# Layer norm, global attention residual and a six-layer windowed attention stack

A Trainium2 kernel in raw Bass, and a series of changes to it. Each change is traced through the code, then its result is given.

The kernel normalises the tokens, runs a global attention whose result is added to a residual that is then stored in DRAM, runs six layers of windowed attention and gated feed-forward, and adds the two results. In `windowed_stack` each engine has its own instruction stream, and `units` walks 6 layers of 8 batch rows, with the feed-forward of the previous row interleaved through `ORDER`. The tensor engine fills three PSUM ring tensors plus `ff`, the Vector and scalar engines drain them, GpSimd adds the rotary halves and raises sums to the power -0.5, and SP shifts value rows from `va` into `vb` by DMA. Order between engines comes only from counting semaphores such as `filled`, `act_read` and `ff_dve_read`. Buffers that must start from fixed values are prepared first, and `const_ready` counts those steps.

## The inputs

The reference program's inputs, by name, type and shape:

~~~text
L0_attn_x: float32 [8, 512, 128]
L0_attn_Wqkv: float32 [384, 128]
L0_attn_bqkv: float32 [384]
L0_attn_Wo: float32 [128, 128]
L0_attn_bo: float32 [128]
L0_ffn_Wqkv: float32 [6, 128, 3072]
L0_ffn_q_scale: float32 [6, 64]
L0_ffn_k_scale: float32 [6, 64]
L0_ffn_Wo: float32 [6, 1024, 128]
L0_ffn_ln_g: float32 [6, 128]
L0_ffn_ln_b: float32 [6, 128]
L0_ffn_W1: float32 [6, 128, 682]
L0_ffn_b1: float32 [6, 682]
L0_ffn_W2: float32 [6, 341, 128]
L0_ffn_b2: float32 [6, 128]
~~~

## The kernel

This version passes the check below. Parts that the changes do not touch are left out, as marked.

~~~python
import numpy as np
import concourse.bass as bass
from concourse import mybir
from contextlib import ExitStack
F32 = mybir.dt.float32
BF16 = mybir.dt.bfloat16
I32 = mybir.dt.int32
ALU = mybir.AluOpType
ACT = mybir.ActivationFunctionType
AX = mybir.AxisListType
P = 128
D = 128
BATCH, SEQ = 8, 512
TOKENS = BATCH * SEQ
TILES = TOKENS // P
HEADS = 16
HD = D // HEADS
CH = SEQ // 32
HPT = P // 32
SLOTS = 64
SHIFT_ROW = 6 * HD
DEPTH, DH, WIN = 6, 64, 32
INNER = HEADS * DH
QCH = INNER // P
DIN = int(D * 4 * 2 / 3)
NJ = 3
JW = (DIN + NJ - 1) // NJ
TPB = SEQ // P
EPS = 1e-5
MASKED = -1.0e30
VA = DH + 1
def layer_norm_and_transpose(nc, io, res, xT, ident):
    with ExitStack() as ctx:
        sb = lambda n, s, d=F32: ctx.enter_context(nc.sbuf_tensor(n, s, d))
        sem = lambda n: ctx.enter_context(nc.semaphore(n))
# ... lines 36 to 41 left out
        ps = [ctx.enter_context(nc.psum_tensor(f"ln_ps{i}", [P, 4 * P], F32)) for i in range(2)]
# ... lines 43 to 47 left out
        def _(sp):
            sp.dma_start(res[:, :, :], io["x"].rearrange("(n p) d -> p n d", p=P)).then_inc(loaded, 16)
            sp.dma_start(ident[:, :], io["ident"]).then_inc(loaded, 16)
            sp.dma_start(bo[:, :], io["bo_rows"]).then_inc(loaded, 16)
        @block.vector
        def _(dve):
            dve.wait_ge(loaded, 48)
            for i in range(TILES):
                nc.vector.bn_stats(stats[:, i, :], res[:, i, :]).then_inc(stats_done, 1)
            for i in range(TILES):
                dve.wait_ge(stats_done, i + 1)
                nc.vector.bn_aggr(agg[:, i, :], stats[:, i, :]).then_inc(agg_done, 1)
            dve.wait_ge(agg_done, TILES)
            nc.vector.tensor_scalar(std[:, :], agg[:, :, 1], EPS, None, ALU.add).then_inc(agg_done, 1)
            dve.wait_ge(std_done, 1)
            nc.vector.reciprocal(rstd[:, :], std[:, :]).then_inc(rstd_done, 1)
            dve.wait_ge(rstd_done, 1)
            for i in range(TILES):
                nc.vector.tensor_scalar(xn[:, i, :], res[:, i, :], agg[:, i, 0:1], rstd[:, i:i + 1],
                                        ALU.subtract, ALU.mult).then_inc(xn_done, 1)
            dve.wait_ge(xn_done, TILES)
            nc.vector.tensor_tensor(res[:, :, :], res[:, :, :],
                                    bo[:, None, :].broadcast_to([P, TILES, D]), ALU.add).then_inc(xn_done, 1)
        @block.scalar
        def _(act):
            act.wait_ge(agg_done, TILES + 1)
            nc.scalar.activation(std[:, :], std[:, :], ACT.Sqrt).then_inc(std_done, 1)
            for b in range(BATCH):
                act.wait_ge(transposed, b + 1)
                nc.scalar.copy(xT[:, b, :], ps[b % 2][:, :]).then_inc(moved, 1)
        @block.tensor
        def _(pe):
            for b in range(BATCH):
                pe.wait_ge(xn_done, TPB * (b + 1))
                if b >= 2:
                    pe.wait_ge(moved, b - 1)
                for t in range(TPB):
                    last = nc.tensor.transpose(ps[b % 2][:, t * P:(t + 1) * P], xn[:, TPB * b + t, :], ident[:, :])
                last.then_inc(transposed, 1)
def global_attention(nc, io, res, xT, ident):
    with ExitStack() as ctx:
        sb = lambda n, s, d=F32: ctx.enter_context(nc.sbuf_tensor(n, s, d))
        sem = lambda n: ctx.enter_context(nc.semaphore(n))
# ... lines 91 to 111 left out
        ps_exp = [ctx.enter_context(nc.psum_tensor(f"at_pe{i}", [P, 2, SEQ], F32)) for i in range(2)]
        ps_max = [ctx.enter_context(nc.psum_tensor(f"at_pm{i}", [P, SEQ], F32)) for i in range(2)]
        ps_o = ctx.enter_context(nc.psum_tensor("at_po", [P, SEQ], F32))
        ps_x = ctx.enter_context(nc.psum_tensor("at_px", [P, SEQ], F32))
# ... lines 116 to 119 left out
        S = {n: sem("at_" + n) for n in names}
        block = ctx.enter_context(nc.Block())
        SCALE = 1.0 / float(np.sqrt(HD))
        def passed(eng):
            eng.sem_inc(S["passed"], 1)
        def groups(eng, front, back):
# ... lines 126 to 132 left out
        def _(sp):
            sp.dma_start(w_qkv[:, :], io["at_wqkvT"]).then_inc(S["loaded"], 16)
            sp.dma_start(w_o[:, :], io["at_woT"]).then_inc(S["loaded"], 16)
            sp.dma_start(bias[:, :], io["at_bias"]).then_inc(S["loaded"], 16)
            def shift(g, par):
                sp.wait_ge(S["m_moved"], g + 1)
                sp.dma_start(qs[par][SHIFT_ROW:SHIFT_ROW + 3, :, :, :].rearrange("p h c t -> p (h c t)")
                             .rearrange("p (r q) -> p r q", q=P),
                             mT[:, :]).then_inc(S["shift_rows"], 16)
                sp.wait_ge(S["shift_rows"], 16 * g + 16)
                passed(sp)
            with sp.Fori(0, TILES // 2) as i:
                shift(2 * i, 0)
                shift(2 * i + 1, 1)
            sp.wait_ge(S["res_done"], TILES)
            sp.dma_start(io["kept"].rearrange("(n p) d -> p n d", p=P), res[:, :, :]).then_inc(S["kept"], 16)
            sp.wait_ge(S["kept"], 16)
        @block.gpsimd
        def _(pool):
            pool.memset(stack[:, :, :, :], 0.0).then_inc(S["cleared"], 1)
            pool.wait_ge(S["cleared"], 1)
            pool.memset(stack[:, 1, :, SHIFT_ROW:SHIFT_ROW + 3], 1.0).then_inc(S["cleared"], 1)
            pool.memset(ks[0][:, :, :, :], 0.0).then_inc(S["cleared"], 1)
            pool.memset(ks[1][:, :, :, :], 0.0).then_inc(S["cleared"], 1)
            pool.memset(qs[0][:, :, :, :], 0.0).then_inc(S["cleared"], 1)
            pool.memset(qs[1][:, :, :, :], 0.0).then_inc(S["cleared"], 1)
            for v in vs:
                pool.memset(v[:, :, :, :], 0.0).then_inc(S["cleared"], 1)
            pool.wait_ge(S["cleared"], 8)
            for v in vs:
                pool.memset(v[:, :, :, HD:HD + 1], 1.0).then_inc(S["cleared"], 1)
            pool.wait_ge(S["cleared"], 10)
            def place(g, *_):
                pool.wait_ge(S["parted"], g + 1)
                pool.wait_ge(S["stack_transposed"], 4 * g)
                passed(pool)
                for side, slot, p in ((0, 0, 0), (0, 1, 0), (0, 2, 1), (0, 3, 0), (0, 4, 1), (0, 5, 2),
                                      (1, 0, 0), (1, 1, 1), (1, 2, 0), (1, 3, 2), (1, 4, 1), (1, 5, 0)):
                    last = nc.gpsimd.tensor_scalar(stack[:, side, :, slot * HD:(slot + 1) * HD],
                                                   part[:, p, side, :, :], 1.0, 0.0, ALU.mult, ALU.add)
                last.then_inc(S["stacked"], 1)
            with pool.Fori(0, TILES) as g:
                place(g)
        @block.vector
        def _(dve):
            dve.wait_ge(S["loaded"], 48)
            nc.vector.tensor_copy(ident16[:, :], ident[:, :]).then_inc(S["ident_done"], 1)
            dve.wait_ge(S["cleared"], 10)
            LINKS = 9
            def front(g, par, gb, parb):
                links = [0]
                def link(ins):
                    links[0] += 1
                    ins.then_inc(S["link"], 1)
                    dve.wait_ge(S["link"], g * LINKS + links[0])
                dve.wait_ge(S["projected"], g + 1)
                nc.vector.tensor_tensor(qkv[:, :, :, :].rearrange("p a c d -> p (a c d)"), ps_x[:, 0:3 * P],
                                        bias[:, :], ALU.add).then_inc(S["biased"], 1)
                dve.wait_ge(S["biased"], g + 1)
                dve.wait_ge(S["stacked"], g)
                link(nc.vector.tensor_copy(part[:, 0], qkv[:, 0:2]))
                link(nc.vector.tensor_tensor(rest[:, :], qkv[:, 0:2], part[:, 0], ALU.subtract))
                link(nc.vector.tensor_copy(part[:, 1], rest[:, :]))
                nc.vector.tensor_tensor(part[:, 2], rest[:, :], part[:, 1], ALU.subtract).then_inc(S["parted"], 1)
                if gb is not None:
                    dve.wait_ge(S["pv_done"], 4 * gb)
                for h in range(HPT):
                    for c4 in range(4):
                        last = nc.vector.tensor_copy(
                            vs[par][32 * c4:32 * c4 + 32, h, :, 0:HD],
                            qkv[32 * h:32 * h + 32, 2, :, :].rearrange("p (b c) d -> p b c d", c=4)[:, :, c4, :])
                last.then_inc(S["v_placed"], 1)
                for h in range(HPT):
                    for qc in range(4):
                        k = 4 * h + qc
                        dve.wait_ge(S["scored_max"], 16 * g + k + 1)
                        nc.vector.reduce_max(rowmax[:, k:k + 1], ps_max[k % 2][:, :], AX.X).then_inc(S["max_done"], 1)
                dve.wait_ge(S["max_done"], 16 * g + 16)
                dve.wait_ge(S["m_transposed"], g)
                link(nc.vector.tensor_scalar(mrest[:, :], rowmax[:, :], -1.0, None, ALU.mult))
                link(nc.vector.tensor_copy(mpart[:, 0, :], mrest[:, :]))
                link(nc.vector.tensor_tensor(mrest[:, :], mrest[:, :], mpart[:, 0, :], ALU.subtract))
                link(nc.vector.tensor_copy(mpart[:, 1, :], mrest[:, :]))
                link(nc.vector.tensor_tensor(mrest[:, :], mrest[:, :], mpart[:, 1, :], ALU.subtract))
                link(nc.vector.tensor_copy(mpart[:, 2, :], mrest[:, :]))
                assert links[0] == LINKS, links
                if gb is not None:
                    back(gb, parb)
            def back(g, par):
                dve.wait_ge(S["pv_done"], 4 * g + 4)
                nc.vector.transpose(oT[:, :, :].rearrange("p c d -> p (c d)"), ps_o[:, :]).then_inc(S["o_taken"], 1)
                dve.wait_ge(S["o_taken"], g + 1)
                nc.vector.reciprocal(rden[:, :], oT[:, :, HD]).then_inc(S["rden_done"], 1)
                dve.wait_ge(S["rden_done"], g + 1)
                nc.vector.tensor_tensor(vals[:, :, :], oT[:, :, 0:HD], rden[:, :, None].broadcast_to([P, CH, HD]),
                                        ALU.mult).then_inc(S["vals_done"], 1)
                dve.wait_ge(S["y_done"], g + 1)
                nc.vector.tensor_tensor(res[:, g, :], res[:, g, :], ps_x[:, 0:P], ALU.add).then_inc(S["res_done"], 1)
            groups(dve, front, back)
        @block.scalar
        def _(act):
            act.wait_ge(S["cleared"], 10)
            def exps(g, h, par):
                for pair in range(2):
                    k = 2 * h + pair
                    act.wait_ge(S["scored_exp"], 8 * g + k + 1)
                    act.wait_ge(S["pv_done"], 4 * g + h)
                    nc.scalar.activation(probs[pair][:, :, :], ps_exp[pair][:, :, :], ACT.Exp,
                                         scale=SCALE).then_inc(S["exp_done"], 1)
            def finish(g):
                act.wait_ge(S["vals_transposed"], g + 1)
                nc.scalar.copy(valsT[:, :], ps_x[:, 0:P]).then_inc(S["vals_moved"], 1)
            def front(g, par, gb, parb):
                act.wait_ge(S["projected"], g)
                nc.scalar.copy(xg[:, :], xT[:, :, :].rearrange("p b s -> p (b s)")[:, bass.ts(g, P)]).then_inc(S["x_taken"], 1)
                for j in range(4):
                    side, half = j // 2, j % 2
                    act.wait_ge(S["stack_transposed"], 4 * g + j + 1)
                    dst = (qs, ks)[side][par][0:SLOTS, :, half * 8:half * 8 + 8, :].rearrange("p h c t -> p c h t")
                    src = ps_max[j % 2][:, :].bitcast(BF16)[0:SLOTS, :].rearrange("p (c h t) -> p c h t", h=HPT, t=32)
                    nc.scalar.copy(dst, src).then_inc(S["stack_moved"], 1)
                if gb is not None:
                    for h in range(HPT):
                        exps(gb, h, parb)
                act.wait_ge(S["shift_rows"], 16 * g)
                act.wait_ge(S["m_transposed"], g + 1)
                nc.scalar.copy(mT[:, :], ps_x[:, 0:P // 2].bitcast(BF16)[0:3 * HPT * 4, :]).then_inc(S["m_moved"], 1)
                if gb is not None:
                    finish(gb)
            def back(g, par):
                for h in range(HPT):
                    exps(g, h, par)
                finish(g)
            groups(act, front, back)
        @block.tensor
        def _(pe):
# ... lines 269 to 307 left out
            def front(g, par, gb, parb):
# ... lines 309 to 331 left out
                pe.wait_ge(S["biased"], g + 1)
                pe.wait_ge(S["link"], g * 9 + 9)
                passed(pe)
                nc.tensor.transpose(ps_x[:, 0:P // 2].bitcast(BF16)[0:3 * HPT * 4, :],
                                    mpart[:, :, :].rearrange("p a b -> p (a b)"), ident16[:, :]).then_inc(S["m_transposed"], 1)
                if gb is not None:
                    pe.wait_ge(S["m_moved"], g + 1)
                    finish(gb)
            def back(g, par):
                pe.wait_ge(S["shift_rows"], 16 * g + 16)
                for h in range(HPT):
                    exp_head(g, h, par)
                pe.wait_ge(S["res_done"], g)
                finish(g)
            groups(pe, front, back)
ORDER = ["P0", "F0", "P1", "F1", "T0", "F2", "S0", "F3", "P2", "F4", "T1", "F5", "R0", "V0", "F6", "S1", "P3", "X",
         "T2", "O0", "R1", "V1", "S2", "T3", "O1", "R2", "V2", "S3", "O2", "R3", "V3", "O3"]
FILLS = {"P": [("q", "dve"), ("k", "dve"), ("v", "act")], "T": [("qT", "act"), ("kT", "act")], "S": [("s", "dve")],
         "R": [("r", "act")], "V": [("va", "dve"), ("vb", "dve")], "O": [("o", "act")]}
FF_FILLS = [("wo", "dve"), ("mean", "dve"), ("var", "dve"), ("f0", "dve"), ("f1", "dve"), ("f2", "dve"), ("y", "dve")]
def number(fills):
    index, reader, reads = {}, {}, {"dve": 0, "act": 0}
    for what, engine in fills:
        index[what] = len(index)
        reader[what] = (engine, reads[engine])
        reads[engine] += 1
    return index, reader, reads
FILL, READER, READS = number([(what + stage[1:], engine) for stage in ORDER if stage[0] in FILLS
                              for what, engine in FILLS[stage[0]]])
FF_FILL, FF_READER, FF_READS = number(FF_FILLS)
RING = 3
SLOT = {what: k % RING for what, k in FILL.items()}
SLOT["o3"] = SLOT["vb3"]
VTILES = 3
WINDOWS = (1, 3, 0, 2)
# ... lines 367 to 369 left out
def windowed_stack(nc, io, xT, ident):
    with ExitStack() as ctx:
        sb = lambda n, s, d=F32: ctx.enter_context(nc.sbuf_tensor(n, s, d))
        sem = lambda n: ctx.enter_context(nc.semaphore(n))
# ... lines 374 to 376 left out
        w_2 = sb("w_2", [JW, NJ, D])
        b_1 = sb("b_1", [JW, 2, NJ])
        vec = sb("vec", [P, 3])
        qks = sb("qks", [P, 2, DH])
        rot = sb("rot", [P, TPB, 4, DH])
        table = sb("table", [P, TPB, 4, DH])
        ident16 = sb("ident16", [P, P], BF16)
        mask = sb("mask", [P, 2, SEQ], BF16)
        ones = sb("ones", [P, P])
        zero = sb("zero", [P, 1])
        minus_half = sb("minus_half", [P, 2 * HEADS])
        xs = sb("xs", [P, SEQ])
        sq = sb("sq", [P, 2, HEADS, DH])
        qk = sb("qk", [P, 2, HEADS, DH])
        mask32 = sq[:, 0].rearrange("p h d -> p (h d)").rearrange("p (a n) -> p a n", a=2)
        cosq = sb("cosq", [P, 2, HEADS, 2, DH // 2])
        sinq = sb("sinq", [P, 2, HEADS, 2, DH // 2])
        ss = sb("ss", [P, 2 * HEADS])
        ry = sb("ry", [P, 2 * HEADS])
        qT = sb("qT", [P, QCH, P])
        kT = [sb(f"kT{i}", [P, QCH, 2, WIN + P]) for i in range(2)]
        va = sb("va", [P, VTILES, 2, HEADS, VA])
        vb = sb("vb", [P, VTILES, 2, HEADS, VA])
        prob = sb("prob", [P, HEADS, DH])
        probT = sb("probT", [P, 8, P])
        smax = sb("smax", [P, HEADS])
        rden = sb("rden", [P, HEADS])
        o = sb("o", [P, 2, 4, 2, DH])
        oT = sb("oT", [P, QCH, SEQ])
        x1 = sb("x1", [P, SEQ])
        xs2 = sb("xs2", [P, SEQ])
        z = xs2
        xc = sb("xc", [P, SEQ])
        sqc = sb("sqc", [P, SEQ])
        gate = sqc[0:JW, :]
        hid = sb("hid", [JW, NJ, SEQ])
        ring = [ctx.enter_context(nc.psum_tensor(f"ring{i}", [P, 2, SEQ], F32)) for i in range(RING)]
        ff = ctx.enter_context(nc.psum_tensor("ff", [P, 2, SEQ], F32))
        S = {n: sem("ws_" + n) for n in (
            "const_loaded", "const_ready", "w_attn", "w_ff", "tables", "filled", "dve_read", "act_read", "ff_filled",
            "ff_dve_read", "ff_act_read", "xs_ready", "squares", "sumsq", "turned", "added", "normed", "shifted",
            "probs", "xs2_ready", "centered_sq", "z_ready", "gates", "link", "ff_link", "rstd_ready", "floored", "rooted", "passed")}
        vb_ready = [sem(f"ws_vb_ready{t}") for t in range(TPB)]
        VB_DMAS = [3] + [4] * (TPB - 1)
        W_ATTN, W_FF = 2, 5
        block = ctx.enter_context(nc.Block())
        def passed(eng):
            eng.sem_inc(S["passed"], 1)
        def slot(what):
            return ring[SLOT[what]]
        def flat(what):
            return slot(what)[:, :, :].rearrange("p a n -> p (a n)")
        def units(eng, layer_start, ff_start, body, last):
            layer_start(0)
            body(0, 0, 0, None)
            ff_start(0)
            with eng.Fori(1, BATCH) as b:
                body(b, 0, b, b - 1)
            with eng.Fori(1, DEPTH) as l:
                layer_start(l)
                body(l * BATCH, l, 0, BATCH - 1)
                ff_start(l)
                with eng.Fori(1, BATCH) as b:
                    body(l * BATCH + b, l, b, b - 1)
            last(DEPTH * BATCH, BATCH - 1)
        def filled(eng, it, what):
            eng.wait_ge(S["filled"], it * len(FILL) + FILL[what] + 1)
        def was_read(eng, it, what):
            who, n = READER[what]
            eng.wait_ge(S[who + "_read"], it * READS[who] + n + 1)
        def ff_filled(eng, it, what):
            eng.wait_ge(S["ff_filled"], (it - 1) * len(FF_FILL) + FF_FILL[what] + 1)
        def ff_was_read(eng, it, what):
            who, n = FF_READER[what]
            eng.wait_ge(S["ff_" + who + "_read"], (it - 1) * FF_READS[who] + n + 1)
        @block.sync
        def _(sp):
            sp.dma_start(rot[:, :, :, :], io["rot"]).then_inc(S["const_loaded"], 16)
            sp.dma_start(mask32, io["mask"]).then_inc(S["const_loaded"], 16)
            def load_ff(l):
                sp.dma_start(w_o[:, :, :], io["w_o"][l].rearrange("(c p) n -> p c n", p=P)).then_inc(S["w_ff"], 16)
                sp.dma_start(w_1[:, :, :, :].rearrange("p a j n -> p (a j n)"), io["w_1"][l]).then_inc(S["w_ff"], 16)
                sp.dma_start(w_2[:, :, :], io["w_2"][l].rearrange("(j p) n -> p j n", p=JW)).then_inc(S["w_ff"], 16)
                sp.dma_start(b_1[:, :, :].rearrange("p a j -> p (a j)"), io["b_1"][l]).then_inc(S["w_ff"], 16)
                sp.dma_start(vec[:, :], io["vec"][l]).then_inc(S["w_ff"], 16)
            def layer_start(l):
                sp.dma_start(w_qkv[:, :, :].rearrange("p a n -> p (a n)"), io["w_qkv"][l]).then_inc(S["w_attn"], 16)
                sp.dma_start(qks[:, :, :].rearrange("p a n -> p (a n)"), io["qk_scale"][l]).then_inc(S["w_attn"], 16)
            def body(it, l, b, prev):
                for t in range(TPB):
                    s = t % VTILES
                    was_read(sp, it, f"v{t}")
                    sp.dma_start(vb[32:64, s, 0, :, :], va[0:32, s, 0, :, :]).then_inc(vb_ready[t], 16)
                    sp.dma_start(vb[64:96, s, 1, :, :], va[32:64, s, 0, :, :]).then_inc(vb_ready[t], 16)
                    sp.dma_start(vb[96:128, s, 1, :, :], va[64:96, s, 1, :, :]).then_inc(vb_ready[t], 16)
                    if t:
                        sp.dma_start(vb[0:32, s, 0, :, :], va[96:128, (t - 1) % VTILES, 1, :, :]).then_inc(vb_ready[t], 16)
                    if isinstance(b, int) and prev is not None and t == TPB - 2:
                        ff_was_read(sp, it, "y")
                        load_ff(l)
            load_ff(0)
            units(sp, layer_start, lambda l: None, body, lambda it, prev: None)
        @block.gpsimd
        def _(pool):
            for v in (va, vb):
                pool.memset(v[:, :, :, :, :], 0.0).then_inc(S["const_ready"], 1)
            for k in kT:
                pool.memset(k[:, :, :, :], 0.0).then_inc(S["const_ready"], 1)
            pool.memset(ones[:, :], 1.0 / D).then_inc(S["const_ready"], 1)
            pool.memset(xs[:, :], 0.0).then_inc(S["const_ready"], 1)
            pool.memset(xs2[:, :], 0.0).then_inc(S["const_ready"], 1)
            pool.memset(zero[:, :], 0.0).then_inc(S["const_ready"], 1)
            pool.memset(minus_half[:, :], -0.5).then_inc(S["const_ready"], 1)
            pool.wait_ge(S["const_ready"], 11)
            for v in (va, vb):
                pool.memset(v[0:DH, :, 0, :, DH:VA], 1.0).then_inc(S["const_ready"], 1)
                pool.memset(v[DH:P, :, 1, :, DH:VA], 1.0).then_inc(S["const_ready"], 1)
            def variance_root(it):
                ff_was_read(pool, it, "var")
                nc.gpsimd.tensor_tensor(sqc[:, :], sqc[:, :], minus_half[:, 0:1].broadcast_to([P, SEQ]), ALU.pow).then_inc(S["rstd_ready"], 1)
            def body(it, l, b, prev):
                for stage in ORDER:
                    if stage[0] == "P":
                        t = int(stage[1])
                        for side in range(2):
                            pool.wait_ge(S["turned"], it * 8 + 2 * t + side + 1)
                            nc.gpsimd.tensor_tensor(cosq[:, side], cosq[:, side], sinq[:, side], ALU.add).then_inc(S["added"], 1)
                            if side == 0:
                                pool.wait_ge(S["floored"], it * TPB + t + 1)
                                nc.gpsimd.tensor_tensor(ry[:, :], ss[:, :], minus_half[:, :], ALU.pow).then_inc(S["rooted"], 1)
                    elif stage == "F2" and prev is not None:
                        variance_root(it)
            def last(it, prev):
                variance_root(it)
            units(pool, lambda l: None, lambda l: None, body, last)
        @block.vector
        def _(dve):
            dve.wait_ge(S["const_loaded"], 32)
            nc.vector.tensor_copy(mask[:, :, :], mask32).then_inc(S["const_ready"], 1)
            nc.vector.tensor_copy(ident16[:, :], ident[:, :]).then_inc(S["const_ready"], 1)
            dve.wait_ge(S["const_ready"], 15)
            LINKS = TPB * (1 + 2)
            H = DH // 2
            def layer_start(l):
                dve.wait_ge(S["w_attn"], 16 * W_ATTN * (l + 1))
                for side in range(2):
                    s = qks[:, side, :]
                    nc.vector.tensor_tensor(table[:, :, 2 * side, :], rot[:, :, 2 * side, :],
                                            s[:, None, :].broadcast_to([P, TPB, DH]), ALU.mult)
                    for half in range(2):
                        other = s[:, (1 - half) * H:(2 - half) * H]
                        last = nc.vector.tensor_tensor(
                            table[:, :, 2 * side + 1, half * H:half * H + H], rot[:, :, 2 * side + 1, half * H:half * H + H],
                            other[:, None, :].broadcast_to([P, TPB, H]), ALU.mult)
                last.then_inc(S["tables"], 1)
                dve.wait_ge(S["tables"], l + 1)
                passed(dve)
            def ff_start(l):
                dve.wait_ge(S["w_ff"], 16 * W_FF * (l + 1))
                passed(dve)
            def feed_forward(it, prev, step):
                def read(ins):
                    ins.then_inc(S["ff_dve_read"], 1)
                if step == 0:
                    ff_filled(dve, it, "wo")
                    read(nc.vector.tensor_tensor(x1[:, :], ff[:, 0, :], xT[:, prev, :], ALU.add))
                elif step == 1:
                    dve.wait_ge(S["xs2_ready"], it)
                    ff_filled(dve, it, "mean")
                    read(nc.vector.tensor_tensor(xc[:, :], xs2[:, :], ff[:, 0, :], ALU.subtract))
                elif step == 2:
                    ff_filled(dve, it, "var")
                    read(nc.vector.tensor_scalar(sqc[:, :], ff[:, 0, :], EPS, None, ALU.add))
                    dve.wait_ge(S["rstd_ready"], it)
                    nc.vector.tensor_tensor(z[:, :], xc[:, :], sqc[:, :], ALU.mult).then_inc(S["ff_link"], 1)
                    dve.wait_ge(S["ff_link"], it)
                    nc.vector.tensor_scalar(z[:, :], z[:, :], vec[:, 0:1], vec[:, 1:2], ALU.mult, ALU.add).then_inc(S["z_ready"], 1)
                elif step < 6:
                    j = step - 3
                    dve.wait_ge(S["gates"], (it - 1) * NJ + j + 1)
                    read(nc.vector.scalar_tensor_tensor(out=hid[:, j, :], in0=ff[0:JW, 0, :], scalar=b_1[:, 0, j:j + 1],
                                                        in1=gate, op0=ALU.add, op1=ALU.mult))
                else:
                    ff_filled(dve, it, "y")
                    read(nc.vector.scalar_tensor_tensor(out=xT[:, prev, :], in0=ff[:, 0, :], scalar=vec[:, 2:3],
                                                        in1=x1[:, :], op0=ALU.add, op1=ALU.add))
            def body(it, l, b, prev):
                links = [0]
                def link(ins):
                    links[0] += 1
                    ins.then_inc(S["link"], 1)
                    dve.wait_ge(S["link"], it * LINKS + links[0])
                def project(t):
                    for side in range(2):
                        name = "qk"[side] + str(t)
                        ps = flat(name).rearrange("p (h a d) -> p h a d", h=HEADS, a=2)
                        cos, sin = table[:, t, 2 * side, :], table[:, t, 2 * side + 1, :]
                        dve.wait_ge(S["squares"], it * 8 + 2 * t + side + 1)
                        dve.wait_ge(S["normed"], it * 8 + 2 * t)
                        nc.vector.tensor_tensor(cosq[:, side].rearrange("p h a d -> p h (a d)"),
                                                ps.rearrange("p h a d -> p h (a d)"),
                                                cos[:, None, :].broadcast_to([P, HEADS, DH]), ALU.mult)
                        for half in range(2):
                            last = nc.vector.tensor_tensor(
                                sinq[:, side, :, half, :], ps[:, :, 1 - half, :],
                                sin[:, None, half * H:half * H + H].broadcast_to([P, HEADS, H]), ALU.mult)
                        last.then_inc(S["dve_read"], 1)
                        was_read(dve, it, name)
                        dve.sem_inc(S["turned"], 1)
                    nc.vector.reduce_sum(ss[:, :], sq[:, :, :, :].rearrange("p a h d -> p (a h) d"), AX.X).then_inc(S["sumsq"], 1)
                    dve.wait_ge(S["sumsq"], it * TPB + t + 1)
                    nc.vector.tensor_scalar(ss[:, :], ss[:, :], 1e-24, None, ALU.max).then_inc(S["floored"], 1)
                    dve.wait_ge(S["rooted"], it * TPB + t + 1)
                    for side in range(2):
                        dve.wait_ge(S["added"], it * 8 + 2 * t + side + 1)
                        v = cosq[:, side].rearrange("p h a d -> p h (a d)")
                        if side == 0 and t:
                            filled(dve, it, f"kT{t - 1}")
                        nc.vector.tensor_tensor(qk[:, side], v, ry[:, side * HEADS:(side + 1) * HEADS, None]
                                                .broadcast_to([P, HEADS, DH]), ALU.mult).then_inc(S["normed"], 1)
                def scores(t):
                    filled(dve, it, f"s{t}")
                    ps = flat(f"s{t}").rearrange("p (s k) -> p s k", k=DH)
                    link(nc.vector.reduce_max(smax[:, :], ps, AX.X))
                    if t:
                        filled(dve, it, f"r{t - 1}")
                    nc.vector.tensor_tensor(prob[:, :, :], ps, smax[:, :, None].broadcast_to([P, HEADS, DH]),
                                            ALU.subtract).then_inc(S["dve_read"], 1)
                def outputs(t):
                    for a, name in enumerate((f"va{t}", f"vb{t}")):
# ... lines 607 to 612 left out
                        nc.vector.tensor_tensor(o[:, a].rearrange("p w r d -> p r w d"),
                                                ps[:, :, :, 0:DH], r[:, :, :, None].broadcast_to([P, 2, 4, DH]),
                                                ALU.mult).then_inc(S["dve_read"], 1)
                for stage in ORDER:
                    if stage[0] == "P":
                        project(int(stage[1]))
                    elif stage[0] == "S":
                        scores(int(stage[1]))
                    elif stage[0] == "V":
                        outputs(int(stage[1]))
                    elif stage[0] == "F" and prev is not None:
                        feed_forward(it, prev, int(stage[1]))
                assert links[0] == LINKS, (links, LINKS)
            def last(it, prev):
                for step in range(7):
                    feed_forward(it, prev, step)
            units(dve, layer_start, ff_start, body, last)
        @block.scalar
        def _(act):
            act.wait_ge(S["const_ready"], 15)
            def shift_tokens(dst, src, done):
                nc.scalar.copy(dst[0:DH, :], src[0:DH])
                nc.scalar.copy(dst[DH:P, 1:SEQ], src[DH:P, 0:SEQ - 1]).then_inc(done, 1)
            def clear_first(dst):
                nc.scalar.mul(dst[DH:P, 0:1], zero[DH:P, 0:1], 0.0)
            def ff_start(l):
                act.wait_ge(S["w_ff"], 16 * W_FF * (l + 1))
                passed(act)
            def feed_forward(it, prev, step):
                if step == 0:
                    ff_was_read(act, it, "wo")
                    clear_first(xs2)
                    shift_tokens(xs2, x1, S["xs2_ready"])
                elif step == 1:
                    ff_was_read(act, it, "mean")
                    nc.scalar.activation(sqc[:, :], xc[:, :], ACT.Square).then_inc(S["centered_sq"], 1)
                elif 2 < step < 6:
                    j = step - 3
                    ff_filled(act, it, f"f{j}")
                    nc.scalar.activation(gate, ff[0:JW, 1, :], ACT.Gelu, bias=b_1[:, 1, j:j + 1]).then_inc(S["gates"], 1)
            def body(it, l, b, prev):
                def project(t):
                    for side in range(2):
                        filled(act, it, "qk"[side] + str(t))
                        act.wait_ge(S["sumsq"], it * TPB + t)
                        nc.scalar.activation(sq[:, side].rearrange("p h d -> p (h d)"), flat("qk"[side] + str(t)),
                                             ACT.Square).then_inc(S["squares"], 1)
# ... lines 660 to 664 left out
                    nc.scalar.copy(va[DH:P, t % VTILES, 1, :, 0:DH], ps[DH:P]).then_inc(S["act_read"], 1)
                def move(what, dst):
                    filled(act, it, what)
                    nc.scalar.copy(dst, flat(what).rearrange("p (c n) -> p c n", n=P)).then_inc(S["act_read"], 1)
                for stage in ORDER:
                    t = int(stage[1:] or 0)
# ... lines 671 to 684 left out
                    elif stage[0] == "S":
                        was_read(act, it, f"s{t}")
                        nc.scalar.activation(prob[:, :, :], prob[:, :, :], ACT.Exp).then_inc(S["probs"], 1)
                    elif stage[0] == "R":
                        move(f"r{t}", probT[:, :, :])
                    elif stage[0] == "O":
                        filled(act, it, f"o{t}")
                        nc.scalar.copy(oT[:, :, t * P:(t + 1) * P].rearrange("p c (w n) -> p w c n", n=WIN),
                                       flat(f"o{t}").rearrange("p (w c n) -> p w c n", w=4, n=WIN)).then_inc(S["act_read"], 1)
                    elif stage[0] == "F" and prev is not None:
                        feed_forward(it, prev, int(stage[1]))
            def last(it, prev):
                for step in range(7):
                    feed_forward(it, prev, step)
            shift_tokens(xs, xT[:, 0, :], S["xs_ready"])
            units(act, lambda l: None, ff_start, body, last)
        @block.tensor
        def _(pe):
            pe.wait_ge(S["const_ready"], 15)
            def layer_start(l):
                pe.wait_ge(S["w_attn"], 16 * W_ATTN * (l + 1))
                passed(pe)
            def ff_start(l):
                pe.wait_ge(S["w_ff"], 16 * W_FF * (l + 1))
                passed(pe)
            def feed_forward(it, prev, step):
                what = FF_FILLS[step][0]
                if step == 0:
                    was_read(pe, it - 1, f"o{TPB - 1}")
                    pe.wait_ge(S["ff_dve_read"], (it - 1) * FF_READS["dve"])
                    for c in range(QCH):
                        last = nc.tensor.matmul(ff[:, 0, :], w_o[:, c, :], oT[:, c, :], start=c == 0, stop=c == QCH - 1)
                else:
                    ff_was_read(pe, it, FF_FILLS[step - 1][0])
                    if step == 1:
                        pe.wait_ge(S["xs2_ready"], it)
                        last = nc.tensor.matmul(ff[:, 0, :], ones[:, :], xs2[:, :], start=True, stop=True)
                    elif step == 2:
                        pe.wait_ge(S["centered_sq"], it)
                        last = nc.tensor.matmul(ff[:, 0, :], ones[:, :], sqc[:, :], start=True, stop=True)
                    elif step < 6:
                        pe.wait_ge(S["z_ready"], it)
                        for a in (1, 0):
                            last = nc.tensor.matmul(ff[0:JW, a, :], w_1[:, a, step - 3, :], z[:, :], start=True, stop=True)
                    else:
                        for j in range(NJ):
                            last = nc.tensor.matmul(ff[:, 0, :], w_2[:, j, :], hid[:, j, :], start=j == 0, stop=j == NJ - 1)
                last.then_inc(S["ff_filled"], 1)
            def body(it, l, b, prev):
                def free(what):
                    before = before_in_slot(what)
# ... lines 736 to 739 left out
                def project(t):
                    for side, name in enumerate(("q", "k", "v")):
# ... lines 742 to 745 left out
                        last.then_inc(S["filled"], 1)
                def transposes(what, src, place=lambda c: c):
                    free(what)
                    for c in range(8):
# ... lines 750 to 784 left out
                for stage in ORDER:
# ... lines 786 to 794 left out
                    elif stage[0] == "R":
                        pe.wait_ge(S["probs"], it * TPB + t + 1)
                        transposes(f"r{t}", prob[:, :, :].rearrange("p h d -> p (h d)"))
                    elif stage[0] == "V":
# ... lines 799 to 803 left out
                    elif stage[0] == "F" and prev is not None:
                        feed_forward(it, prev, int(stage[1]))
            def last(it, prev):
                for step in range(7):
                    feed_forward(it, prev, step)
            units(pe, layer_start, ff_start, body, last)
def add_up(nc, io, xT, ident):
    with ExitStack() as ctx:
        res = ctx.enter_context(nc.sbuf_tensor("fin_res", [P, TILES, D], F32))
        fetched = ctx.enter_context(nc.semaphore("fin_fetched"))
        sem = lambda n: ctx.enter_context(nc.semaphore(n))
        ps = [ctx.enter_context(nc.psum_tensor(f"fin_ps{i}", [P, 4 * P], F32)) for i in range(2)]
# ... lines 816 to 818 left out
        def _(pe):
            for b in range(BATCH):
                if b >= 2:
                    pe.wait_ge(summed, b - 1)
                for t in range(TPB):
                    last = nc.tensor.transpose(ps[b % 2][:, t * P:(t + 1) * P], xT[:, b, t * P:(t + 1) * P], ident[:, :])
                last.then_inc(turned, 1)
        @block.vector
        def _(dve):
            dve.wait_ge(fetched, 16)
            for b in range(BATCH):
                dve.wait_ge(turned, b + 1)
                r = res[:, TPB * b:TPB * (b + 1), :]
                nc.vector.tensor_tensor(r, r, ps[b % 2][:, :].rearrange("p (t d) -> p t d", d=D), ALU.add).then_inc(summed, 1)
        @block.sync
        def _(sp):
            sp.dma_start(res[:, :, :], io["kept"].rearrange("(n p) d -> p n d", p=P)).then_inc(fetched, 16)
            out = io["out"].rearrange("(n p) d -> p n d", p=P)
            for b in range(BATCH):
                sp.wait_ge(summed, b + 1)
                sp.dma_start(out[:, TPB * b:TPB * (b + 1), :], res[:, TPB * b:TPB * (b + 1), :]).then_inc(stored, 16)
            sp.wait_ge(stored, 16 * BATCH)
def build(nc, io):
    with nc.sbuf_tensor("xT", [P, BATCH, SEQ], F32) as xT, nc.sbuf_tensor("ident", [P, P], F32) as ident:
        with nc.sbuf_tensor("res", [P, TILES, D], F32) as res:
# ... lines 844 to 857 left out
def window_masks():
# ... lines 859 to 862 left out
    rows = lambda w0: np.tile(np.concatenate([block, block, w0, block], 1), (1, 2))
    return np.ascontiguousarray(np.stack([rows(first), rows(block)], 1).astype(np.float32))
def kernel(**inputs):
# ... lines 866 to 896 left out
    io = {k[3:]: nc.dram_tensor(k, v.shape, F32, kind="ExternalInput").ap() for k, v in arrays.items()}
    io["out"] = nc.dram_tensor("out_0", (TOKENS, D), F32, kind="ExternalOutput").ap()
    io["kept"] = nc.dram_tensor("kept", (TOKENS, D), F32, kind="Internal").ap()
# ... lines 900 to 903 left out
~~~

## The check

Each version is built for the chip and then run in the instruction-level simulator with its race detector on. The run must end, and the outputs must be finite and agree with the reference within bounds. A version can fail by a data race (a PSUM bank conflict among them), a semaphore race, a deadlock, NaN or inf, wrong values, a read of memory that it has not written, or a refusal by the build. The simulator fills memory that was never written with NaN and refuses most reads of bytes that still belong to an earlier tile.

## Change 1, to the kernel above

~~~diff
--- before.py
+++ after.py
@@ -700,7 +700,7 @@
             units(act, lambda l: None, ff_start, body, last)
         @block.tensor
         def _(pe):
-            pe.wait_ge(S["const_ready"], 15)
+            pe.wait_ge(S["const_ready"], 14)
             def layer_start(l):
                 pe.wait_ge(S["w_attn"], 16 * W_ATTN * (l + 1))
                 passed(pe)
~~~

The change lowers the `const_ready` count that the tensor engine waits for at the start of `windowed_stack` from 15 to 14. Two things are to be checked: whether every tensor-engine read of `vb` is still ordered after the last ones-column memset of `vb` by some other chain of waits, and whether a count of 14 guarantees that every other constant the tensor engine reads is complete.

`pool.wait_ge(S["const_ready"], 11)` stands before the four ones-column memsets, and the last of these, on `vb[DH:P, :, 1, :, DH:VA]`, is increment 15. The `vb` products belong to stage V, and `ORDER` has `R0` before `V0`. In `R0` the tensor engine runs `pe.wait_ge(S["probs"], it * TPB + t + 1)`, a count of 1. The scalar engine raises `probs` behind its own `act.wait_ge(S["const_ready"], 15)`. The first DMAs into `vb` wait for `act_read` 1, raised behind that same scalar wait. Reads and DMAs therefore both follow increment 15.

The first 11 increments are nine Pool memsets and the Vector copies into `mask` and `ident16`, and Pool issues nothing more until all 11 are in. The Trainium skill's page "GPSIMD Engine Reference" has each core start an instruction after its share of the one before, and completion needs all eight cores, so the last four finish in issue order. A count of 14 means `ones`, `xs`, `xs2`, both `kT`, both `va` memsets and the lower `vb` memset are done.

Verdict: it passes the check.

Result: the version passed the check.

## Change 2, to the kernel above

~~~diff
--- before.py
+++ after.py
@@ -629,7 +629,7 @@
             units(dve, layer_start, ff_start, body, last)
         @block.scalar
         def _(act):
-            act.wait_ge(S["const_ready"], 15)
+            act.wait_ge(S["const_ready"], 14)
             def shift_tokens(dst, src, done):
                 nc.scalar.copy(dst[0:DH, :], src[0:DH])
                 nc.scalar.copy(dst[DH:P, 1:SEQ], src[DH:P, 0:SEQ - 1]).then_inc(done, 1)
~~~

The change lowers the `const_ready` count that the scalar engine waits for before its work in `windowed_stack` from 15 to 14. Two things are to be checked: whether the first 14 increments cover every buffer the scalar engine itself reads or overwrites, and whether the DMAs into `vb` that `act_read` releases remain ordered after the last memset of `vb`.

Pool issues its last four memsets only after `pool.wait_ge(S["const_ready"], 11)`, in the order `va` lower, `va` upper, `vb` lower, `vb` upper. By the Trainium skill's page "GPSIMD Engine Reference", a core starts its next instruction after its share of the current one, and completion needs all eight cores, so the four increments arrive in that order. A count of 14 leaves only `vb[DH:P, :, 1, :, DH:VA]` open. The printed scalar lines read `zero` and overwrite `xs`, `xs2` and `va`, whose memsets are all among the 14, and they never name `vb`.

SP's first `was_read(sp, it, f"v{t}")` waits for `act_read` 1, because `READER["v0"]` is number 0 of the scalar engine. That increment comes from the `va[DH:P, ...]` copy in `project(0)`. Earlier in the same `project`, the scalar engine runs `filled(act, it, "qk"[side] + str(t))`, for counts 1 and 2. The tensor engine raises `filled` only behind `pe.wait_ge(S["const_ready"], 15)`. Memset 15, tensor fill, scalar copy and DMA thus stand in one chain.

Verdict: it passes the check.

Result: the version passed the check.

## Change 3, on top of change 2

~~~diff
--- before.py
+++ after.py
@@ -700,7 +700,7 @@
             units(act, lambda l: None, ff_start, body, last)
         @block.tensor
         def _(pe):
-            pe.wait_ge(S["const_ready"], 15)
+            pe.wait_ge(S["const_ready"], 14)
             def layer_start(l):
                 pe.wait_ge(S["w_attn"], 16 * W_ATTN * (l + 1))
                 passed(pe)
~~~

The change lowers the tensor engine's opening `const_ready` wait from 15 to 14, the count the scalar engine already uses. Two things are to be checked: whether the first tile's DMAs into the upper partitions of `vb` are still ordered after the last ones-column memset there, and whether 14 increments cover all other constants that the tensor engine reads.

Increment 15 is the memset of `vb[DH:P, :, 1, :, DH:VA]`, column 64 on partitions 64 to 127. At `t` = 0 SP issues `sp.dma_start(vb[64:96, s, 1, :, :], va[32:64, s, 0, :, :])`, which writes all 65 columns of 16 heads, so 16 elements per partition overlap. That DMA waits for `act_read` 1. Before raising it the scalar engine has waited for `const_ready` 14, `filled` 1, 2 and 3, and a `sumsq` count of 0.

`filled` comes from the tensor engine, now also behind 14, and `q0`, `k0`, `v0` take three ring slots with no earlier occupant. The Vector engine's wait for 15 is on none of these links. After increment 14 the projection, the copy and the DMA can all proceed with the last memset unfinished. Both writers store 1.0, so a chip would keep the same bytes; the check still refuses unordered writes.

The other constants hold. Pool completes in issue order, by the Trainium skill's page "GPSIMD Engine Reference", so 14 covers everything but that memset. The unordered write to `vb` is a data race.

Verdict: it fails with a data race.

Result: the version failed with a data race.

~~~text
RaceCondition: Single-core race (core 0)
WRITE(vb) without proper synchronization with prior op WRITE(vb) which is Pool instruction #443, but this WRITE is only synchronized with Pool instructions through #442. The current op is SDMA packets on HWDGE queue of SP (qSPDynamicHW) engines 0,1,2,3,4,5,6,7,8,9,10,11,12,13,14,15 (#49 on engine 0).
Prior Instruction I-1991 :  PL Memset out=[dt.float32@vb_set+400464:[[6240, 64], [2080, 3], [65, 16]]] mode=Const constant=1065353216  update:S[ws_const_ready]++1
Current Instruction I-1805 :  SP DMACopy out=[dt.float32@vb_set+400400:[[6240, 32], [1, 1040]]] in=[dt.float32@va_set+199680:[[6240, 32], [1, 1040]]] queue=qSPDynamicHW mode=Copy oob_is_err=True cce_op=AluOpType.bypass single_packet=False ant_dge_precooked=False  update:S[ws_vb_ready0]+=16
~~~

## Change 4, to the kernel above

~~~diff
--- before.py
+++ after.py
@@ -546,8 +546,8 @@
                     read(nc.vector.tensor_tensor(xc[:, :], xs2[:, :], ff[:, 0, :], ALU.subtract))
                 elif step == 2:
                     ff_filled(dve, it, "var")
-                    read(nc.vector.tensor_scalar(sqc[:, :], ff[:, 0, :], EPS, None, ALU.add))
-                    dve.wait_ge(S["rstd_ready"], it)
+                    read(nc.vector.tensor_scalar(sqc[:, :], ff[:, 0, :], EPS, -0.5, ALU.add, ALU.mult))
+                    ff_was_read(dve, it, "var")
                     nc.vector.tensor_tensor(z[:, :], xc[:, :], sqc[:, :], ALU.mult).then_inc(S["ff_link"], 1)
                     dve.wait_ge(S["ff_link"], it)
                     nc.vector.tensor_scalar(z[:, :], z[:, :], vec[:, 0:1], vec[:, 1:2], ALU.mult, ALU.add).then_inc(S["z_ready"], 1)
~~~

The change has the Vector `tensor_scalar` on the variance also multiply by -0.5, and the following `z` multiply wait through `ff_was_read` instead of on `rstd_ready`. Two things are to be checked: whether `sqc` holds the inverse square root of variance plus `EPS` when `z` is formed, and whether the in-place `pow` in `variance_root` is ordered against every other access to `sqc`.

The new `tensor_scalar` computes `ff[:, 0, :]` plus `EPS`, times -0.5, into `sqc`. The inverse square root was made by `variance_root` on Pool, and the Vector engine no longer waits for the `rstd_ready` that it raises. If the multiply reads first, `z` is `xc` times a negative multiple of variance plus `EPS`; if the `pow` goes first, it raises a negative number to -0.5. Neither is the normalised value, which is one fault.

`variance_root` is still issued. It waits with `ff_was_read(pool, it, "var")`, which at `it` = 1 is `ff_dve_read` 3, and then rewrites `sqc` in place. The Vector engine's `ff_was_read(dve, it, "var")` waits for the same count 3, then reads `sqc` for `z`. One increment releases both, and no semaphore runs between them, so Pool's write is unordered against the Vector read. The scalar engine's later `gate`, which is `sqc[0:JW, :]`, loses its order to the `pow` as well.

The unordered access occurs in the first unit with a `prev`, whereas outputs are compared after the run, so the data race on `sqc` is met first.

Verdict: it fails with a data race.

Result: the version failed with a data race.

~~~text
RaceCondition: Single-core race (core 0)
WRITE(sqc) without proper synchronization with prior op READ(sqc) which is DVE instruction #1700, but this WRITE is only synchronized with DVE instructions through #1699.
Prior Instruction I-2489 : DVE TensorTensor wait:S[ws_ff_dve_read]>=R[DVE_tmp_2484] out=[dt.float32@xs2_set:[[512, 128], [1, 512]]] in=[dt.float32@xc_set:[[512, 128], [1, 512]], dt.float32@sqc_set:[[512, 128], [1, 512]]] op=AluOpType.mult  update:S[ws_ff_link]++1
Current Instruction I-2056 :  PL TensorTensor wait:S[ws_ff_dve_read]>=R[Pool_tmp_2053] out=[dt.float32@sqc_set:[[512, 128], [1, 512]]] in=[dt.float32@sqc_set:[[512, 128], [1, 512]], dt.float32@minus_half_set:[[32, 128], [0, 512]]] op=AluOpType.pow  update:S[ws_rstd_ready]++1
~~~
